# Reworked attention stage: double-buffered linked-maximum scan, leaky slope moved from ScalarE to VectorE, and in-place triple-buffered edge weights

A Trainium2 kernel in raw Bass, reviewed for correctness before it was run.

## The reference

~~~python
import numpy as np
import jax
import jax.numpy as jnp
def _softmax(x, axis=-1):
    return jax.nn.softmax(x, axis=axis)
def _gelu(x):
    return jax.nn.gelu(x, approximate=True)
def _silu(x):
    return jax.nn.silu(x)
def _sigmoid(x):
    return jax.nn.sigmoid(x)
def _layernorm(x, axis=-1, eps=1e-05):
    m = jnp.mean(x, axis=axis, keepdims=True)
    v = jnp.var(x, axis=axis, keepdims=True)
    return (x - m) / jnp.sqrt(v + eps)
def _scatter_add(tgt, idx, src, axis=0):
    return tgt.at[idx].add(src)
def _segment_sum(src, seg, n):
    return jax.ops.segment_sum(src, seg, n)
kernel_name = 'mk_gnn_resnorm_d2_gnn_r32_6052f0'
def setup_inputs(seed: int=0):
    np.random.seed(seed)
    _w = jnp.asarray
    def _rec_inputs():
        import jax
        import jax.numpy as jnp
        _gk = jax.random.key(seed)
        x = -0.0006008 + 1.001 * jax.random.normal(jax.random.fold_in(_gk, 1), (3125, 128), jnp.float32)
        _s = jax.random.randint(jax.random.fold_in(_gk, 2), (50000,), 0, 3125, jnp.int32)
        _d = jax.random.randint(jax.random.fold_in(_gk, 3), (50000,), 0, 3125, jnp.int32)
        _loop = jnp.arange(3125, dtype=jnp.int32)
        src = jnp.concatenate([_s, _d, _loop])
        dst = jnp.concatenate([_d, _s, _loop])
        _o = jnp.argsort(dst, stable=True)
        src = src[_o]
        dst = dst[_o]
        edge_attr_20 = jax.random.uniform(jax.random.fold_in(_gk, 12), (103125, 20), jnp.float32, 0.0, 1)
        edge_weight = jax.random.uniform(jax.random.fold_in(_gk, 14), (103125,), jnp.float32, 0.0, 0.999998)
        return (x, src, dst, edge_attr_20, edge_weight)
    x, src, dst, edge_attr_20, edge_weight = _rec_inputs()
    def _L0_gnn_setup():
        import jax, jax.numpy as jnp
        import numpy as np
        N_ATOMS = 625
        N_PAIRS = 20000
        N_BASIS = 128
        N_FILTERS = 128
        N_RBF = 20
        def ssp(v):
            return jax.nn.softplus(v) - jnp.log(2.0)
        key = jax.random.key(seed)
        ks = jax.random.split(key, 16)
        s = 0.05
        return {'x': jax.random.normal(ks[0], (N_ATOMS, N_BASIS), dtype=jnp.float32), 'f_ij': jax.random.uniform(ks[1], (N_PAIRS, N_RBF), dtype=jnp.float32), 'rcut_ij': jax.random.uniform(ks[2], (N_PAIRS,), dtype=jnp.float32), 'idx_i': jax.random.randint(ks[3], (N_PAIRS,), 0, N_ATOMS), 'idx_j': jax.random.randint(ks[4], (N_PAIRS,), 0, N_ATOMS), 'W_in': jax.random.normal(ks[5], (N_BASIS, N_FILTERS), dtype=jnp.float32) * s, 'b_in': jnp.zeros((N_FILTERS,), dtype=jnp.float32), 'Wf1': jax.random.normal(ks[6], (N_RBF, N_FILTERS), dtype=jnp.float32) * s, 'bf1': jnp.zeros((N_FILTERS,), dtype=jnp.float32), 'Wf2': jax.random.normal(ks[7], (N_FILTERS, N_FILTERS), dtype=jnp.float32) * s, 'bf2': jnp.zeros((N_FILTERS,), dtype=jnp.float32), 'Wo1': jax.random.normal(ks[8], (N_FILTERS, N_BASIS), dtype=jnp.float32) * s, 'bo1': jnp.zeros((N_BASIS,), dtype=jnp.float32), 'Wo2': jax.random.normal(ks[9], (N_BASIS, N_BASIS), dtype=jnp.float32) * s, 'bo2': jnp.zeros((N_BASIS,), dtype=jnp.float32)}
    _L0_gnn_all = _L0_gnn_setup()
    _L0_gnn_in = {k: v for k, v in _L0_gnn_all.items() if k in ('W_in', 'b_in', 'Wf1', 'bf1', 'Wf2', 'bf2', 'Wo1', 'bo1', 'Wo2', 'bo2')}
    del _L0_gnn_all
    def _L1_gnn_setup():
        import jax, jax.numpy as jnp
        import numpy as np
        N_NODES = 50000
        N_EDGES = 50000
        DIM = 128
        SLOPE = 0.2
        key = jax.random.key(seed)
        ks = jax.random.split(key, 9)
        indices = jax.random.randint(ks[0], (2, N_EDGES), 0, N_NODES)
        features = jax.random.normal(ks[1], (N_NODES, DIM), dtype=jnp.float32)
        W1_w = jax.random.normal(ks[2], (DIM, DIM), dtype=jnp.float32) * 0.05
        W1_b = jax.random.normal(ks[3], (DIM,), dtype=jnp.float32) * 0.05
        W2_w = jax.random.normal(ks[4], (DIM, DIM), dtype=jnp.float32) * 0.05
        W2_b = jax.random.normal(ks[5], (DIM,), dtype=jnp.float32) * 0.05
        Watt_w = jax.random.normal(ks[6], (DIM, DIM), dtype=jnp.float32) * 0.05
        Watt_b = jax.random.normal(ks[7], (DIM,), dtype=jnp.float32) * 0.05
        a = jax.random.normal(ks[8], (2 * DIM, 1), dtype=jnp.float32) * 0.05
        return {'indices': indices, 'features': features, 'num_nodes': N_NODES, 'W1_w': W1_w, 'W1_b': W1_b, 'W2_w': W2_w, 'W2_b': W2_b, 'Watt_w': Watt_w, 'Watt_b': Watt_b, 'a': a}
    _L1_gnn_all = _L1_gnn_setup()
    _L1_gnn_in = {k: v for k, v in _L1_gnn_all.items() if k in ('W1_w', 'W1_b', 'W2_w', 'W2_b', 'Watt_w', 'Watt_b', 'a')}
    del _L1_gnn_all
    return {'x': x, 'src': src, 'dst': dst, 'edge_attr_20': edge_attr_20, 'edge_weight': edge_weight, 'L0_gnn_W_in': _L0_gnn_in['W_in'], 'L0_gnn_b_in': _L0_gnn_in['b_in'], 'L0_gnn_Wf1': _L0_gnn_in['Wf1'], 'L0_gnn_bf1': _L0_gnn_in['bf1'], 'L0_gnn_Wf2': _L0_gnn_in['Wf2'], 'L0_gnn_bf2': _L0_gnn_in['bf2'], 'L0_gnn_Wo1': _L0_gnn_in['Wo1'], 'L0_gnn_bo1': _L0_gnn_in['bo1'], 'L0_gnn_Wo2': _L0_gnn_in['Wo2'], 'L0_gnn_bo2': _L0_gnn_in['bo2'], 'L1_gnn_W1_w': _L1_gnn_in['W1_w'], 'L1_gnn_W1_b': _L1_gnn_in['W1_b'], 'L1_gnn_W2_w': _L1_gnn_in['W2_w'], 'L1_gnn_W2_b': _L1_gnn_in['W2_b'], 'L1_gnn_Watt_w': _L1_gnn_in['Watt_w'], 'L1_gnn_Watt_b': _L1_gnn_in['Watt_b'], 'L1_gnn_a': _L1_gnn_in['a']}
def reference(x, src, dst, edge_attr_20, edge_weight, L0_gnn_W_in, L0_gnn_b_in, L0_gnn_Wf1, L0_gnn_bf1, L0_gnn_Wf2, L0_gnn_bf2, L0_gnn_Wo1, L0_gnn_bo1, L0_gnn_Wo2, L0_gnn_bo2, L1_gnn_W1_w, L1_gnn_W1_b, L1_gnn_W2_w, L1_gnn_W2_b, L1_gnn_Watt_w, L1_gnn_Watt_b, L1_gnn_a):
    import jax
    import jax.numpy as jnp
    def _L0_gnn_ref(x, f_ij, rcut_ij, idx_i, idx_j, W_in, b_in, Wf1, bf1, Wf2, bf2, Wo1, bo1, Wo2, bo2):
        import jax, jax.numpy as jnp
        import numpy as np
        N_ATOMS = 625
        N_PAIRS = 20000
        N_BASIS = 128
        N_FILTERS = 128
        N_RBF = 20
        def ssp(v):
            return jax.nn.softplus(v) - jnp.log(2.0)
        n_atoms = x.shape[0]
        h = x @ W_in + b_in
        Wij = ssp(f_ij @ Wf1 + bf1) @ Wf2 + bf2
        Wij = Wij * rcut_ij[:, None]
        x_ij = h[idx_j] * Wij
        agg = jax.ops.segment_sum(x_ij, idx_i, num_segments=n_atoms)
        out = ssp(agg @ Wo1 + bo1) @ Wo2 + bo2
        return out
    def _L1_gnn_ref(indices, features, num_nodes, W1_w, W1_b, W2_w, W2_b, Watt_w, Watt_b, a):
        import jax, jax.numpy as jnp
        import numpy as np
        N_NODES = 50000
        N_EDGES = 50000
        DIM = 128
        SLOPE = 0.2
        src, dst = (indices[0], indices[1])
        d = W1_w.shape[1]
        h_att = features @ Watt_w + Watt_b
        a1, a2 = (a[:d], a[d:])
        e = jax.nn.leaky_relu(h_att[src] @ a1 + h_att[dst] @ a2, SLOPE)
        e = e - jnp.max(e)
        exp_e = jnp.exp(e)
        denom = jax.ops.segment_sum(exp_e, dst, num_segments=num_nodes)
        alpha = exp_e / (denom[dst] + 1e-09)
        h_msg = features @ W1_w + W1_b
        weighted = h_msg[src] * alpha
        h_neigh = jax.ops.segment_sum(weighted, dst, num_segments=num_nodes)
        h_self = features
        sum_h = h_self + h_neigh
        prod_h = h_self * h_neigh
        return jax.nn.leaky_relu(sum_h + prod_h @ W2_w + W2_b, SLOPE)
    edge_index = jnp.stack([src, dst])
    x = _layernorm(x + _L0_gnn_ref(x, edge_attr_20, edge_weight, src, dst, L0_gnn_W_in, L0_gnn_b_in, L0_gnn_Wf1, L0_gnn_bf1, L0_gnn_Wf2, L0_gnn_bf2, L0_gnn_Wo1, L0_gnn_bo1, L0_gnn_Wo2, L0_gnn_bo2), axis=-1)
    x = _layernorm(x + _L1_gnn_ref(edge_index, x, 3125, L1_gnn_W1_w, L1_gnn_W1_b, L1_gnn_W2_w, L1_gnn_W2_b, L1_gnn_Watt_w, L1_gnn_Watt_b, L1_gnn_a), axis=-1)
    return x
_drawn_inputs = setup_inputs
def setup_inputs(seed=0):
    import zlib
    import numpy as np
    out = dict(_drawn_inputs(seed))
    spreads = {'L0_gnn_b_in': (0.0, 0.275),
     'L0_gnn_bf1': (0.0, 0.768),
     'L0_gnn_bf2': (0.0, 0.41),
     'L0_gnn_bo1': (0.0, 2.0),
     'L0_gnn_bo2': (0.0, 0.8)}
    factors = {'edge_attr_20': 8.0,
     'edge_weight': 3.139,
     'L0_gnn_Wf1': 4.096,
     'L0_gnn_Wf2': 3.863,
     'L1_gnn_Watt_w': 4.788,
     'L1_gnn_Watt_b': 200.0,
     'L1_gnn_a': 4.962}
    for name, (base, spread) in spreads.items():
        noise = np.random.default_rng([zlib.crc32(name.encode()), seed]).standard_normal(out[name].shape)
        drawn = base * np.exp(spread * noise) if base else spread * noise
        out[name] = jnp.asarray(drawn.astype(out[name].dtype))
    for name, factor in factors.items():
        out[name] = (out[name] * factor).astype(out[name].dtype)
    return out
~~~

## The kernel before

This version failed with a data race:

~~~text
RaceCondition: Single-core race (core 0)
WRITE(linked) without proper synchronization with prior op WRITE(linked) which is DVE instruction #3011, but this WRITE is only synchronized with DVE instructions through #3010.
Prior Instruction I-5987 : DVE TENSOR_TENSOR_REDUCE_MULT_MAX wait:S[gm]>=2 out=[dt.float32@linked_set:[[3150, 128], [1, 3150]], dt.float32@best_set:[[25, 128], [1, 1]]] in=[dt.uint8@mask_set:[[78750, 128], [1, 3150]], dt.float32@s2_pos_set:[[3150, 128], [1, 3150]], 0, 1] isa_opcode=174 verify=True op_name=TENSOR_TENSOR_REDUCE_MULT_MAX rd1_en=True subdim=0 shape=CustomDveShape.TTSS imm2=0.0 row=1 perf_max=0 stateful=False 
Current Instruction I-5988 : DVE TENSOR_TENSOR_REDUCE_MULT_MAX out=[dt.float32@linked_set:[[3150, 128], [1, 3150]], dt.float32@best_set+1:[[25, 128], [1, 1]]] in=[dt.uint8@mask_set+3150:[[78750, 128], [1, 3150]], dt.float32@s2_pos_set:[[3150, 128], [1, 3150]], 0, 1] isa_opcode=174 verify=True op_name=TENSOR_TENSOR_REDUCE_MULT_MAX rd1_en=True subdim=0 shape=CustomDveShape.TTSS imm2=0.0 row=1 perf_max=0 stateful=False 
~~~

Parts that the change does not touch are left out, as marked.

~~~python
from contextlib import ExitStack
import concourse.bass as bass
from concourse import mybir
F32 = mybir.dt.float32
BF16 = mybir.dt.bfloat16
I32 = mybir.dt.int32
I16 = mybir.dt.int16
U8 = mybir.dt.uint8
ALU = mybir.AluOpType
ACT = mybir.ActivationFunctionType
AX = mybir.AxisListType.X
P = 128
N, D = 3125, 128
NB = -(-N // P)
NP = NB * P
CB = 5
NC = NB // CB
CN = CB * P
Q = 126
QN = NB * Q
CQ = CB * Q
E, RBF = 103125, 20
WG = 1024
NG = -(-E // WG)
EP = NG * WG
NT = EP // P
HALF = 512
TQ = HALF // P
TG = WG // P
PAD_DST = 4095
TROWS = -(-(N + P) // P) * P
MR = D + 2
W = 6
KT = 3
NK = QN // W
NPAIR = NK * KT
NKT = Q // W
TP = NKT * KT
GB = 3
GP = GB * KT
KW = NB * W
OR = 3
SC = 7
MAXP = -(-SC * P // KT) - 1
CS_RUN, CS_UNDER, CS_PASSES = 10, 12, 17
ROUND = 8388608.0
HG = 5
HB = NB // HG
LN2 = 0.6931471805599453
EPS = 1e-5
SLOPE = 0.2
LOW = -1e30
def build(nc, a, out):
    ctx = ExitStack()
    with ctx:
        def sb(name, shape, dt=F32):
            return ctx.enter_context(nc.sbuf_tensor(name, shape, dt))
        def sem(name):
            return ctx.enter_context(nc.semaphore(name))
        def sems(name, n):
            return [sem(f"{name}{k}") for k in range(n)]
        def dram(name, shape, dt=F32):
            return nc.dram_tensor(name, shape, dt).ap()
# ... lines 64 to 71 left out
        ps_v = ctx.enter_context(nc.psum_tensor("ps_v", [P, 2, 512], F32))
        ps_wh = ctx.enter_context(nc.psum_tensor("ps_wh", [P, 2, 2, 512], F32))
        ps_d = ctx.enter_context(nc.psum_tensor("ps_d", [P, 2, 512], F32))
# ... lines 75 to 137 left out
        with ExitStack() as prep:
            def tmp(name, shape, dt=F32):
                return prep.enter_context(nc.sbuf_tensor(name, shape, dt))
# ... lines 141 to 202 left out
            CONST_LOADS = [
# ... lines 204 to 212 left out
            def _(act):
# ... lines 214 to 220 left out
                for c in range(NC):
                    act.wait_ge(h_mm, c + 1)
                    nc.scalar.activation(h3[:, c * CB:(c + 1) * CB, 0:D],
                                         ps_v_flat[:, 0:CN].rearrange("p (b d) -> p b d", d=D),
                                         ACT.Copy).then_inc(h_hi, 1)
                    act.wait_ge(h_rest, c + 1)
                    nc.scalar.activation(h3[:, c * CB:(c + 1) * CB, D:2 * D], h_left[:, :, :],
                                         ACT.Copy).then_inc(h_mid, 1)
            @block.gpsimd
            def _(pool):
                nc.gpsimd.memset(ident[:], 0.0).then_inc(pool_made, 1)
                nc.gpsimd.memset(ltri[:], 1.0).then_inc(pool_made, 1)
                pool.wait_ge(pool_made, 2)
# ... lines 234 to 273 left out
            def _(dve):
                done = [0]
                def link(ins):
                    done[0] += 1
                    ins.then_inc(small, 1)
                    dve.wait_ge(small, done[0])
                link(nc.vector.memset(ones_row[:], 1.0))
                nc.vector.memset(lo_in[:], N - 1).then_inc(range_fill, 1)
# ... lines 282 to 345 left out
        with ExitStack() as conv:
            def tmp(name, shape, dt=F32):
                return conv.enter_context(nc.sbuf_tensor(name, shape, dt))
# ... lines 349 to 415 left out
            def _(pe):
                n_win = value(pe, ctrl[0:1, NG:NG + 1], NB, 1)
                def hidden(i, j):
                    pe.wait_ge(f_in[j], (i + 1) * 16)
                    need(pe, filt_done[j], i)
                    nc.tensor.matmul(ps_v[:, j, :], wf1[:], f_t[:, j, :], start=True, stop=True).then_inc(v_done[j], 1)
                def filter_and_h(i, j):
                    need(pe, x_done[j], i)
# ... lines 424 to 471 left out
            def _(act):
                def softplus(i, j):
                    n = i * 2 + j + 1
                    act.wait_ge(v_done[j], i + 1)
                    nc.scalar.activation(sp_abs[:], ps_v[:, j, :], ACT.Abs).then_inc(abs_done, 1)
                    act.wait_ge(abs_done, n)
                    nc.scalar.activation(sp_exp[:], sp_abs[:], ACT.Exp, scale=-1.0).then_inc(exp_done, 1)
                    act.wait_ge(exp_done, n)
                    need(act, filt_done[j], i)
                    nc.scalar.activation(sp_log[:, j, :], sp_exp[:], ACT.Ln, bias=1.0).then_inc(log_done[j], 1)
                def copy_h(i, j):
                    act.wait_ge(wh_done[j], i + 1)
                    need(act, x_done[j], i)
                    nc.scalar.activation(h_edge[:, j, :, :].rearrange("p (k q) d -> p k (q d)", k=2),
                                         ps_wh[:, j, :, 2 * D:4 * D], ACT.Copy).then_inc(h_copied[j], 1)
                def copy_rows(i, j):
                    act.wait_ge(d_done[j], i + 1)
                    for q in range(TQ):
                        need(act, added[j][q], i * 16)
                    nc.scalar.activation(rows_out[:, j, :, :].rearrange("p q d -> p (q d)"), ps_d[:, j, :],
                                         ACT.Copy).then_inc(out_done[j], 1)
                def steps(i, first, last):
                    for j in range(2):
# ... lines 495 to 510 left out
            def _(dve):
# ... lines 512 to 520 left out
                def filters(i, j):
                    dve.wait_ge(log_done[j], i + 1)
                    need(dve, wh_done[j], i)
                    nc.vector.scalar_tensor_tensor(filt[:, j, :], ps_v[:, j, :], 0.0, sp_log[:, j, :], ALU.max,
                                                   ALU.add).then_inc(filt_done[j], 1)
                def rows(i, j):
                    dve.wait_ge(src_in[j], (i + 1) * 16)
                    need(dve, d_done[j], i)
                    for q in range(TQ):
                        t = i * TG + j * TQ + q
                        ins = nc.vector.scalar_tensor_tensor(same[:, j, q, :], src_bc[:, j, q * P:(q + 1) * P],
                                                             src_f[:, bass.ds(t, 1)], ltri[:], ALU.is_equal,
                                                             ALU.mult, accum_out=count[:, j, q:q + 1])
                    ins.then_inc(same_done[j], 1)
                    dve.wait_ge(same_done[j], i + 1)
                    nc.vector.scalar_tensor_tensor(row_f[:, j, :], count[:, j, :], 1.0,
                                                   src_less_trash[:, bass.ds(i * TG + j * TQ, TQ)], ALU.is_equal,
                                                   ALU.mult).then_inc(row_part[j], 1)
                    dve.wait_ge(row_part[j], i + 1)
                    for q in range(TQ):
                        need(dve, added[j][q], i * 16)
                    nc.vector.tensor_scalar(row_i[:, j, :], row_f[:, j, :], trash[:, 0:1], None,
                                            ALU.add).then_inc(row_done[j], 1)
                def products(i, j):
                    dve.wait_ge(h_copied[j], i + 1)
                    for q in range(TQ):
                        t = i * TG + j * TQ + q
                        ins = nc.vector.scalar_tensor_tensor(x_edge[:, j, q, :],
                                                             ps_wh[:, j, q // 2, q % 2 * D:(q % 2 + 1) * D],
                                                             w_col[:, bass.ds(t, 1)], h_edge[:, j, q, :], ALU.mult,
                                                             ALU.mult)
                    ins.then_inc(x_done[j], 1)
                def steps(i, last):
# ... lines 554 to 570 left out
            def _(pool):
                def step(i, j):
                    pool.wait_ge(out_done[j], i + 1)
                    pool.wait_ge(row_done[j], i + 1)
                    for q in range(TQ):
# ... lines 576 to 580 left out
                        pool.indirect_dma_start(sum_table[q], bass.IndirectOffsetOnAxis(row_i[:, j, q:q + 1], 0),
                                                rows_out[:, j, q, :], None,
                                                compute_op=ALU.add).then_inc(added[j][q], 16)
                step(0, 0)
                step(0, 1)
                with pool.Fori(1, NG) as i:
                    step(i, 0)
                    step(i, 1)
                for j in range(2):
                    for q in range(TQ):
                        pool.wait_ge(added[j][q], NG * 16)
        room = sb("room", [P, 2, NP])
        x1 = room[:, 0, :].rearrange("p (b d) -> p b d", d=D)
        x1_t = room[:, 1, :]
        loan = sb("loan", [P, QN + NB * MR])
        s2_b = loan[:, 0:QN]
        msg_sb = loan[:, QN:QN + NB * MR].rearrange("p (b m) -> p b m", m=MR)
        neg_gmax = sb("neg_gmax", [P, 1])
        ln_var = sb("ln_var", [P, NB])
        ln_mean = sb("ln_mean", [P, NB])
        ln_std = sb("ln_std", [P, NB])
        ln_rstd = sb("ln_rstd", [P, NB])
        c_tab = dram("c_tab", [NB, P, NB, Q])
        cnt = ctx.enter_context(ExitStack())
        def carry(name, shape, dt=F32):
            return cnt.enter_context(nc.sbuf_tensor(name, shape, dt))
        key_part = carry("key_part", [P, 3, SC, P], BF16)
        lo_part = carry("lo_part", [P, SC, P], BF16)
        blk_key = carry("blk_key", [P, NK])
        tid = carry("tid", [P, SC])
        iota_lo = carry("iota_lo", [P, P], BF16)
        iota_key = carry("iota_key", [P, KW], BF16)
        passes = carry("passes", [1, 1], I32)
        tile_of = carry("tile_of", [P, NK, KT], I16)
        with ExitStack() as ranges:
            def tmp(name, shape, dt=F32):
                return ranges.enter_context(nc.sbuf_tensor(name, shape, dt))
# ... lines 618 to 671 left out
            def _(dve):
                done = [0]
                def link(ins):
                    done[0] += 1
                    ins.then_inc(cs, 1)
                    dve.wait_ge(cs, done[0])
                dve.wait_ge(e7_in, 32)
                dve.wait_ge(made, 7)
# ... lines 680 to 763 left out
            def _(act):
                act.wait_ge(range_mm, 1)
                nc.scalar.activation(upto[:, 0:NK // 2 + 1], ps_d[:, 0, 0:NK // 2 + 1], ACT.Copy)
                nc.scalar.activation(upto[:, NK // 2 + 1:NK], ps_d[:, 1, 0:NK // 2], ACT.Copy).then_inc(upto_sb, 1)
        mask = cnt.enter_context(nc.sbuf_tensor("mask", [P, NB, QN], U8))
        with ExitStack() as count:
            def tmp(name, shape, dt=F32):
                return count.enter_context(nc.sbuf_tensor(name, shape, dt))
# ... lines 772 to 796 left out
            TGR = NKT // GB
            BANKS = [(0, 7), (7, 14), (14, 21), (21, 25)]
# ... lines 799 to 806 left out
            def counted(o):
                return o.rearrange("p (b h d) -> p b h d", h=NB, d=W)
            def pairs(pe, done):
                for k, (t0, t1) in enumerate(BANKS):
                    o = slice(t0 * TP, t1 * TP)
# ... lines 812 to 816 left out
                    for c in range(SC):
                        mm = nc.tensor.matmul(lo_bank(k)[:, 0:n], lo_part[:, c, :], pick[:, c, o], start=c == 0,
                                              stop=c == SC - 1)
                    mm.then_inc(done, 1)
            def keys(k):
                t0, t1 = BANKS[k]
# ... lines 823 to 854 left out
            def _(sp):
# ... lines 856 to 861 left out
                with sp.If(n_pass > 1):
                    sp.wait_ge(c_mask, NB)
                    with sp.Fori(1, n_pass) as k:
                        sp.wait_ge(l_key, k * len(BANKS))
                        with sp.Fori(0, NB) as t:
                            at = k * NB + t
# ... lines 868 to 874 left out
            def _(pool):
                for t in range(NB):
                    pool.wait_ge(c_sb, (t + 1) * TGR)
                    nc.gpsimd.tensor_scalar(mask[:, :, t * Q:(t + 1) * Q], stage[:, t % 2, :, :], 1.0, 0.0, ALU.min,
                                            ALU.max).then_inc(c_mask, 1)
                n_pass = value(pool, passes[0:1, 0:1], MAXP + 1, 1)
                with pool.If(n_pass > 1):
                    with pool.Fori(1, n_pass) as k:
                        with pool.Fori(0, NB) as t:
                            at = k * NB + t
                            pool.wait_ge(l_add, at * TGR + (1 - NB) * TGR)
                            nc.gpsimd.tensor_scalar(mask[:, :, bass.ds(t * Q, Q)], stage[:, 0, :, :], 1.0, 0.0, ALU.min,
                                                    ALU.max).then_inc(l_mask, 1)
            @block.vector
            def _(dve):
# ... lines 890 to 893 left out
                for k in range(len(BANKS)):
                    dve.wait_ge(pair_mm, k + 1)
                    keys(k).then_inc(keyed, 1)
                dve.wait_ge(keyed, len(BANKS))
                dve.wait_ge(lo_sb, len(BANKS))
                for g in range(NB * TGR):
                    if g >= OR:
# ... lines 901 to 903 left out
                with dve.If(n_pass > 1):
                    dve.wait_ge(c_mm, NB * TGR)
                    dve.wait_ge(c_sb, NB * TGR)
                    with dve.Fori(1, n_pass) as k:
# ... lines 908 to 913 left out
                        ins.then_inc(l_pick, 1)
                        dve.wait_ge(l_pair, k * len(BANKS))
                        for b in range(len(BANKS)):
                            keys(b).then_inc(l_key, 1)
                        dve.wait_ge(l_key, k * len(BANKS))
                        dve.wait_ge(l_lo, k * len(BANKS))
                        with dve.Fori(0, NB) as t:
                            at = k * NB + t
# ... lines 922 to 929 left out
            def _(pe):
                pe.wait_ge(pick_done, 1)
                pairs(pe, pair_mm)
                pe.wait_ge(lo_sb, len(BANKS))
                for g in range(NB * TGR):
                    pe.wait_ge(oh_done, g + 1)
# ... lines 936 to 939 left out
                with pe.If(n_pass > 1):
                    pe.wait_ge(c_sb, NB * TGR)
                    with pe.Fori(1, n_pass) as k:
                        pe.wait_ge(l_pick, k * 2)
                        pairs(pe, l_pair)
                        pe.wait_ge(l_lo, k * len(BANKS))
                        with pe.Fori(0, NB) as t:
                            for g in range(TGR):
# ... lines 948 to 950 left out
            def _(act):
# ... lines 952 to 954 left out
                for t in range(NB):
# ... lines 956 to 958 left out
                    for g in range(TGR):
                        n = t * TGR + g
                        act.wait_ge(c_mm, n + 1)
                        nc.scalar.activation(cells(t % 2, g * GB * W), counted(count_bank(n)), ACT.Copy).then_inc(c_sb, 1)
                n_pass = value(act, passes[0:1, 0:1], MAXP + 1, 1)
                with act.If(n_pass > 1):
                    with act.Fori(1, n_pass) as k:
                        act.wait_ge(l_pair, k * len(BANKS))
                        for b in range(len(BANKS)):
                            los(b).then_inc(l_lo, 1)
        def stats(dve, src, st, mv, c, stat_done, aggr_done):
# ... lines 970 to 978 left out
            return nc.vector.tensor_scalar(ln_var[0:Q, c * CB:(c + 1) * CB], mv[:, :, 1], EPS, None, ALU.add)
        def slots(flat, rows, width):
            return flat[0:rows, 0:CB * P].rearrange("p (b n) -> p b n", n=P)[:, :, 0:width]
        with ExitStack() as nodes:
            def tmp(name, shape, dt=F32):
                return nodes.enter_context(nc.sbuf_tensor(name, shape, dt))
# ... lines 985 to 1020 left out
            def _(sp):
                whole = N // Q
                sp.dma_start(x1[0:Q, :, :], a["x_rows"][0:QN, :].rearrange("(b p) d -> p b d", p=Q)).then_inc(x_in, 16)
                for c in range(NC):
                    need(sp, agg_mm, c)
# ... lines 1026 to 1030 left out
            def _(pool):
                nc.gpsimd.memset(x1_t[:, QN:NP], 0.0).then_inc(xt_zero, 1)
            @block.tensor
            def _(pe):
# ... lines 1035 to 1055 left out
                for c in range(NC):
# ... lines 1057 to 1064 left out
                    for k in range(2):
                        mm = nc.tensor.matmul(ps_d[:, k, 0:CQ // 2], wa2b[:],
                                              x1_t[:, c * CQ + k * (CQ // 2):c * CQ + (k + 1) * (CQ // 2)],
                                              start=True, stop=True)
                    mm.then_inc(s2_mm, 1)
                pe.wait_ge(xt_zero, 1)
                for c in range(NC):
                    if c >= 2:
                        pe.wait_ge(msg_done, c - 1)
                    for b in range(CB):
                        o = ps_wh[:, c % 2, b // 3, b % 3 * MR:(b % 3 + 1) * MR]
                        nc.tensor.matmul(o, x1_t[:, (c * CB + b) * P:(c * CB + b + 1) * P], w1x[:], start=True,
                                         stop=False)
# ... lines 1078 to 1080 left out
            def _(act):
                for c in range(NC):
                    act.wait_ge(o1_mm, c + 1)
                    need(act, o1_sp, c)
                    nc.scalar.activation(n_abs[:, :, :], ps_wh[:, 0, :, 0:CQ // 2], ACT.Abs,
                                         bias=bo1[:, 0:1]).then_inc(o1_abs, 1)
                    act.wait_ge(o1_abs, c + 1)
                    nc.scalar.activation(n_exp[:, :, :], n_abs[:, :, :], ACT.Exp, scale=-1.0).then_inc(o1_exp, 1)
                    act.wait_ge(o1_exp, c + 1)
                    nc.scalar.activation(n_log[:, :, :], n_exp[:, :, :], ACT.Ln, bias=1.0).then_inc(o1_log, 1)
                act.wait_ge(var_done, NC)
                nc.scalar.activation(ln_std[0:Q, :], ln_var[0:Q, :], ACT.Sqrt).then_inc(std_done, 1)
                for c in range(NC):
                    act.wait_ge(xt_mm, c + 1)
                    nc.scalar.activation(x1_t[:, c * CQ:(c + 1) * CQ].rearrange("p (b n) -> p b n", n=Q),
                                         slots(ps_v_flat, P, Q), ACT.Copy).then_inc(xt_done, 1)
                for c in range(NC):
                    act.wait_ge(msg_mm, c + 1)
                    nc.scalar.activation(msg_sb[:, c * CB:c * CB + 3, :].rearrange("p b d -> p (b d)"),
                                         ps_wh[:, c % 2, 0, 0:3 * MR], ACT.Copy)
                    nc.scalar.activation(msg_sb[:, c * CB + 3:(c + 1) * CB, :].rearrange("p b d -> p (b d)"),
                                         ps_wh[:, c % 2, 1, 0:2 * MR], ACT.Copy).then_inc(msg_done, 1)
            @block.vector
            def _(dve):
                dve.wait_ge(x_in, 16)
                for c in range(NC):
# ... lines 1107 to 1110 left out
                    dve.wait_ge(o1_abs, c + 1)
                    nc.vector.tensor_scalar(n_pos[:, :, :], ps_wh[:, 0, :, 0:CQ // 2], bo1[:, 0:1], 0.0, ALU.add,
                                            ALU.max).then_inc(o1_pos, 1)
                    dve.wait_ge(o1_pos, c + 1)
                    dve.wait_ge(o1_log, c + 1)
# ... lines 1116 to 1119 left out
                    xs = x1[0:Q, c * CB:(c + 1) * CB, :]
                    nc.vector.tensor_tensor(xs, ps_d_flat[0:Q, 0:CB * P].rearrange("p (b d) -> p b d", d=D), xs,
                                            ALU.add).then_inc(z_sum, 1)
                    dve.wait_ge(z_sum, c + 1)
# ... lines 1124 to 1127 left out
                for c in range(NC):
                    for b in range(CB):
                        k = c * CB + b
                        ins = nc.vector.tensor_scalar(x1[0:Q, k, :], x1[0:Q, k, :], ln_mean[0:Q, k:k + 1],
                                                      ln_rstd[0:Q, k:k + 1], ALU.subtract, ALU.mult)
                    ins.then_inc(x1_done, 1)
                    dve.wait_ge(s2_mm, c + 1)
                    nc.vector.tensor_copy(s2_b[:, c * CQ:(c + 1) * CQ].rearrange("p (k n) -> p k n", k=2),
                                          ps_d[:, :, 0:CQ // 2]).then_inc(s2_done, 1)
        with ExitStack() as peak:
            def tmp(name, shape, dt=F32):
                return peak.enter_context(nc.sbuf_tensor(name, shape, dt))
            s2_low = tmp("s2_low", [P, 1])
            low_less = tmp("low_less", [P, 1])
            s2_pos = tmp("s2_pos", [P, QN])
            linked = tmp("linked", [P, QN])
            best = tmp("best", [P, NB])
            none_low = tmp("none_low", [P, NB])
            raised = tmp("raised", [P, NB])
            cand = tmp("cand", [P, NB])
            cand_max = tmp("cand_max", [P, 1])
            all_max = tmp("all_max", [1, 1])
            top_e = tmp("top_e", [P, 1])
            top_neg = tmp("top_neg", [P, 1])
            gm = sem("gm")
            turned = sem("turned")
            spread = sem("spread")
            block = peak.enter_context(nc.Block())
            @block.vector
            def _(dve):
                done = [0]
                def link(ins):
                    done[0] += 1
                    ins.then_inc(gm, 1)
                    dve.wait_ge(gm, done[0])
                link(nc.vector.tensor_reduce(s2_low[:], s2_b[:], AX, ALU.min))
                nc.vector.tensor_scalar(low_less[:], s2_low[:], -1.0, None, ALU.add)
                link(nc.vector.tensor_scalar(s2_pos[:], s2_b[:], s2_low[:, 0:1], 1.0, ALU.subtract, ALU.add))
                for h in range(NB):
                    ins = nc.vector.tensor_tensor_reduce(linked[:], mask[:, h, :], s2_pos[:], 1.0, 0.0, ALU.mult,
                                                         ALU.max, best[:, h:h + 1])
                link(ins)
                nc.vector.tensor_scalar(none_low[:], best[:], 0.5, LOW, ALU.is_lt, ALU.mult)
                link(nc.vector.scalar_tensor_tensor(raised[:], best[:], low_less[:, 0:1], msg_sb[:, :, MR - 1], ALU.add,
                                                    ALU.add))
                link(nc.vector.tensor_tensor(cand[:], raised[:], none_low[:], ALU.add))
                link(nc.vector.tensor_reduce(cand_max[:], cand[:], AX, ALU.max))
                dve.wait_ge(turned, 1)
                link(nc.vector.tensor_reduce(all_max[:], ps_v[0:1, 0, 0:P], AX, ALU.max))
                dve.wait_ge(spread, 1)
                link(nc.vector.tensor_copy(top_e[:], ps_v[:, 1, 0:1]))
                link(nc.vector.tensor_scalar(top_neg[:], top_e[:], -SLOPE, None, ALU.mult))
                link(nc.vector.scalar_tensor_tensor(neg_gmax[:], top_e[:], -1.0, top_neg[:], ALU.mult, ALU.min))
                assert done[0] == 10
            @block.tensor
            def _(pe):
                pe.wait_ge(gm, 6)
                nc.tensor.matmul(ps_v[0:1, 0, 0:P], cand_max[:], ident[:], start=True, stop=True).then_inc(turned, 1)
                pe.wait_ge(gm, 7)
                nc.tensor.matmul(ps_v[:, 1, 0:1], ones_row[:, 0:P], all_max[:], start=True, stop=True).then_inc(spread, 1)
        cnt.close()
        with ExitStack() as last:
            def tmp(name, shape, dt=F32):
                return last.enter_context(nc.sbuf_tensor(name, shape, dt))
            c_in = tmp("c_in", [P, 3, CB, HG, Q])
            expo = tmp("expo", [P, 2, CB, HG, Q])
            wgt = tmp("wgt", [P, 2, CB, HG, Q])
            denom = tmp("denom", [Q, CB])
            inv = tmp("inv", [Q, CB])
            neigh = tmp("neigh", [Q, CB, D])
            prod = tmp("prod", [P, CQ])
            total = tmp("total", [P, CQ])
            steep = tmp("steep", [Q, CB, D])
            y = tmp("y", [Q, NB, D])
            st = tmp("st2", [Q, CB, 6])
            mv = tmp("mv2", [Q, CB, 2])
            c_here = sems("c_here", 3)
            z_done = sem("z_done")
            e_done = sem("e_done")
            w_done = sem("w_done")
            a_used = sem("a_used")
            den_done = sem("den_done")
            inv_done = sem("inv_done")
            neigh_done = sem("neigh_done")
            nt_mm = sem("nt_mm")
            mix_done = sem("mix_done")
            y_mm = sem("y_mm")
            steep_done = sem("steep_done")
            y_done = sem("y_done")
            stat_done = sem("stat2_done")
            aggr_done = sem("aggr2_done")
            var_done = sem("var2_done")
            std_done = sem("std2_done")
            rstd_done = sem("rstd2_done")
            norm_done = sem("norm_done")
            stored = sem("stored")
            UNITS = [(c, h) for c in range(NC) for h in range(HB)]
            def num(c, b, n):
                return ps_wh[0:Q, c % 2, b // 3, b % 3 * MR:b % 3 * MR + n]
            block = last.enter_context(nc.Block())
            @block.sync
            def _(sp):
                whole = N // Q
                for n, (c, h) in enumerate(UNITS):
                    if n >= 3:
                        sp.wait_ge(w_done, n - 2)
                    sp.dma_start(c_in[:, n % 3, :, :, :],
                                 c_tab[c * CB:(c + 1) * CB, :, h * HG:(h + 1) * HG, :].rearrange("t p h n -> p t h n")
                                 ).then_inc(c_here[n % 3], 16)
                for c in range(NC):
                    sp.wait_ge(norm_done, c + 1)
                    n = min(CB, whole - c * CB)
                    sp.dma_start(out[c * CQ:c * CQ + n * Q, :].rearrange("(b p) d -> p b d", p=Q),
                                 y[:, c * CB:c * CB + n, :]).then_inc(stored, 16)
                sp.dma_start(out[whole * Q:N, :], y[0:N - whole * Q, whole, :]).then_inc(stored, 16)
                sp.wait_ge(stored, (NC + 1) * 16)
            @block.scalar
            def _(act):
                def slope(c):
                    act.wait_ge(y_mm, c + 1)
                    need(act, y_done, c)
                    nc.scalar.activation(steep[:, :, :], ps_d_flat[0:Q, 0:CB * P].rearrange("p (b d) -> p b d", d=D),
                                         ACT.Prelu, alpha=SLOPE).then_inc(steep_done, 1)
                for n, (c, h) in enumerate(UNITS):
                    if n >= 2:
                        act.wait_ge(w_done, n - 1)
                    for k in range(HG):
                        z = nc.scalar.activation(expo[:, n % 2, :, k, :],
                                                 s2_b[:, c * CQ:(c + 1) * CQ].rearrange("p (t n) -> p t n", n=Q),
                                                 ACT.Prelu, bias=msg_sb[:, h * HG + k, MR - 1:MR], alpha=SLOPE)
                    z.then_inc(z_done, 1)
                    act.wait_ge(z_done, n + 1)
                    flat = expo[:, n % 2, :, :, :].rearrange("p t h n -> p (t h n)")
                    nc.scalar.activation(flat, flat, ACT.Exp, bias=neg_gmax[:, 0:1]).then_inc(e_done, 1)
                    if c and h == 2:
                        slope(c - 1)
                slope(NC - 1)
                act.wait_ge(var_done, NC)
                nc.scalar.activation(ln_std[0:Q, :], ln_var[0:Q, :], ACT.Sqrt).then_inc(std_done, 1)
            @block.vector
            def _(dve):
                def average(c):
                    dve.wait_ge(a_used, (c + 1) * HB)
                    for k, n in ((0, 3), (1, 2)):
                        dens = ps_wh[0:Q, c % 2, k, 0:n * MR].rearrange("p (b m) -> p b m", m=MR)[:, :, D]
                        ins = nc.vector.tensor_scalar(denom[:, k * 3:k * 3 + n], dens, 1e-9, None, ALU.add)
                    ins.then_inc(den_done, 1)
                    dve.wait_ge(den_done, c + 1)
                    nc.vector.reciprocal(inv[:], denom[:]).then_inc(inv_done, 1)
                    dve.wait_ge(inv_done, c + 1)
                    need(dve, nt_mm, c)
                    for b in range(CB):
                        ins = nc.vector.tensor_scalar(neigh[:, b, :], num(c, b, D), inv[:, b:b + 1], None, ALU.mult)
                    ins.then_inc(neigh_done, 1)
                def mix(c):
                    dve.wait_ge(nt_mm, c + 1)
                    need(dve, y_mm, c)
                    x = x1_t[:, c * CQ:(c + 1) * CQ].rearrange("p (b n) -> p b n", n=Q)
                    nc.vector.tensor_tensor(prod[:].rearrange("p (b n) -> p b n", n=Q), slots(ps_v_flat, P, Q), x,
                                            ALU.mult)
                    nc.vector.tensor_tensor(total[:].rearrange("p (b n) -> p b n", n=Q), slots(ps_v_flat, P, Q), x,
                                            ALU.add).then_inc(mix_done, 1)
                def finish_rows(c):
                    dve.wait_ge(steep_done, c + 1)
                    nc.vector.tensor_tensor(y[:, c * CB:(c + 1) * CB, :], steep[:, :, :],
                                            x1[0:Q, c * CB:(c + 1) * CB, :], ALU.add).then_inc(y_done, 1)
                    dve.wait_ge(y_done, c + 1)
                    stats(dve, y, st, mv, c, stat_done, aggr_done).then_inc(var_done, 1)
                for n, (c, h) in enumerate(UNITS):
                    dve.wait_ge(c_here[n % 3], (n // 3 + 1) * 16)
                    dve.wait_ge(e_done, n + 1)
                    if n >= 2:
                        dve.wait_ge(a_used, n - 1)
                    nc.vector.scalar_tensor_tensor(wgt[:, n % 2, :, :, :].rearrange("p t h n -> p (t h n)"),
                                                   expo[:, n % 2, :, :, :].rearrange("p t h n -> p (t h n)"), 1.0,
                                                   c_in[:, n % 3, :, :, :].rearrange("p t h n -> p (t h n)"), ALU.min,
                                                   ALU.mult).then_inc(w_done, 1)
                    if c and h == 1:
                        average(c - 1)
                    if c and h == 2:
                        mix(c - 1)
                    if c and h == 3:
                        finish_rows(c - 1)
                average(NC - 1)
                mix(NC - 1)
                finish_rows(NC - 1)
                dve.wait_ge(std_done, 1)
                nc.vector.reciprocal(ln_rstd[0:Q, :], ln_std[0:Q, :]).then_inc(rstd_done, 1)
                dve.wait_ge(rstd_done, 1)
                for c in range(NC):
                    for b in range(CB):
                        k = c * CB + b
                        ins = nc.vector.tensor_scalar(y[:, k, :], y[:, k, :], ln_mean[0:Q, k:k + 1],
                                                      ln_rstd[0:Q, k:k + 1], ALU.subtract, ALU.mult)
                    ins.then_inc(norm_done, 1)
            @block.tensor
            def _(pe):
                def turn(c):
                    pe.wait_ge(neigh_done, c + 1)
                    need(pe, mix_done, c)
                    for b in range(CB):
                        mm = nc.tensor.matmul(ps_v_flat[:, b * P:b * P + Q], neigh[:, b, :], ident[0:Q, 0:Q], start=True,
                                              stop=True)
                    mm.then_inc(nt_mm, 1)
                def output(c):
                    pe.wait_ge(mix_done, c + 1)
                    need(pe, steep_done, c)
                    for b in range(CB):
                        o = ps_d_flat[0:Q, b * P:(b + 1) * P]
                        nc.tensor.matmul(o, prod[:, b * Q:(b + 1) * Q], w2[:], start=True, stop=False)
                        nc.tensor.matmul(o, total[:, b * Q:(b + 1) * Q], ident[:], start=False, stop=False)
                        mm = nc.tensor.matmul(o, ones_row[:, 0:Q], b2[:], start=False, stop=True)
                    mm.then_inc(y_mm, 1)
                for n, (c, h) in enumerate(UNITS):
                    pe.wait_ge(w_done, n + 1)
                    if h == 0 and c >= 2:
                        pe.wait_ge(neigh_done, c - 1)
                    for k in range(HG):
                        for b in range(CB):
                            mm = nc.tensor.matmul(num(c, b, D + 1), wgt[:, n % 2, b, k, :], msg_sb[:, h * HG + k, 0:D + 1],
                                                  start=h == 0 and k == 0 and b % 3 == 0, stop=h == HB - 1 and k == HG - 1,
                                                  skip_group_check=True)
                    mm.then_inc(a_used, 1)
                    if c and h == 1:
                        turn(c - 1)
                    if c and h == 2:
                        output(c - 1)
                turn(NC - 1)
                output(NC - 1)
def kernel(**inputs):
    import numpy as np
    import concourse.bacc as bacc
    from concourse.bass_utils import run_bass_kernel_spmd
    get = {k: np.asarray(v) for k, v in inputs.items()}
    pad = EP - E
# ... lines 1363 to 1383 left out
    args = {k: nc.dram_tensor("in_" + k, v.shape, mybir.dt.from_np(v.dtype), kind="ExternalInput").ap()
            for k, v in arrays.items()}
    out = nc.dram_tensor("out", (N, D), F32, kind="ExternalOutput").ap()
# ... lines 1387 to 1389 left out
~~~

## The change

The change orders the 25 linked-maximum reductions by giving their elementwise output two bf16 slots and a semaphore of its own. It also replaces the two Prelu uses. The leaky ReLU of `s1 + s2` becomes `max(s2, SLOPE*s2 + (SLOPE-1)*s1)` on VectorE, and `s1 - gmax` is folded into the bias of the Exp. `expo` disappears: each unit is bent, exponentiated and multiplied by its counts in place in one of three `wgt` slots, with VectorE bending one unit ahead. The output slope becomes a scaled Copy on ScalarE followed by a VectorE max.

~~~diff
--- before.py
+++ after.py
@@ -595,8 +595,10 @@
         loan = sb("loan", [P, QN + NB * MR])
         s2_b = loan[:, 0:QN]
         msg_sb = loan[:, QN:QN + NB * MR].rearrange("p (b m) -> p b m", m=MR)
         neg_gmax = sb("neg_gmax", [P, 1])
+        s1_less = sb("s1_less", [P, NB])
+        s1_back = sb("s1_back", [P, NB])
         ln_var = sb("ln_var", [P, NB])
         ln_mean = sb("ln_mean", [P, NB])
         ln_std = sb("ln_std", [P, NB])
         ln_rstd = sb("ln_rstd", [P, NB])
@@ -1139,9 +1141,9 @@
                 return peak.enter_context(nc.sbuf_tensor(name, shape, dt))
             s2_low = tmp("s2_low", [P, 1])
             low_less = tmp("low_less", [P, 1])
             s2_pos = tmp("s2_pos", [P, QN])
-            linked = tmp("linked", [P, QN])
+            linked = tmp("linked", [P, 2, QN], BF16)
             best = tmp("best", [P, NB])
             none_low = tmp("none_low", [P, NB])
             raised = tmp("raised", [P, NB])
             cand = tmp("cand", [P, NB])
@@ -1149,8 +1151,9 @@
             all_max = tmp("all_max", [1, 1])
             top_e = tmp("top_e", [P, 1])
             top_neg = tmp("top_neg", [P, 1])
             gm = sem("gm")
+            linked_done = sem("linked_done")
             turned = sem("turned")
             spread = sem("spread")
             block = peak.enter_context(nc.Block())
             @block.vector
@@ -1163,11 +1166,13 @@
                 link(nc.vector.tensor_reduce(s2_low[:], s2_b[:], AX, ALU.min))
                 nc.vector.tensor_scalar(low_less[:], s2_low[:], -1.0, None, ALU.add)
                 link(nc.vector.tensor_scalar(s2_pos[:], s2_b[:], s2_low[:, 0:1], 1.0, ALU.subtract, ALU.add))
                 for h in range(NB):
-                    ins = nc.vector.tensor_tensor_reduce(linked[:], mask[:, h, :], s2_pos[:], 1.0, 0.0, ALU.mult,
-                                                         ALU.max, best[:, h:h + 1])
-                link(ins)
+                    if h >= 2:
+                        dve.wait_ge(linked_done, h - 1)
+                    ins = nc.vector.tensor_tensor_reduce(linked[:, h % 2, :], mask[:, h, :], s2_pos[:], 1.0, 0.0, ALU.mult,
+                                                         ALU.max, best[:, h:h + 1]).then_inc(linked_done, 1)
+                dve.wait_ge(linked_done, NB)
                 nc.vector.tensor_scalar(none_low[:], best[:], 0.5, LOW, ALU.is_lt, ALU.mult)
                 link(nc.vector.scalar_tensor_tensor(raised[:], best[:], low_less[:, 0:1], msg_sb[:, :, MR - 1], ALU.add,
                                                     ALU.add))
                 link(nc.vector.tensor_tensor(cand[:], raised[:], none_low[:], ALU.add))
@@ -1177,32 +1182,36 @@
                 dve.wait_ge(spread, 1)
                 link(nc.vector.tensor_copy(top_e[:], ps_v[:, 1, 0:1]))
                 link(nc.vector.tensor_scalar(top_neg[:], top_e[:], -SLOPE, None, ALU.mult))
                 link(nc.vector.scalar_tensor_tensor(neg_gmax[:], top_e[:], -1.0, top_neg[:], ALU.mult, ALU.min))
-                assert done[0] == 10
+                nc.vector.tensor_scalar(s1_less[:], msg_sb[:, :, MR - 1], neg_gmax[:, 0:1], None, ALU.add)
+                nc.vector.tensor_scalar(s1_back[:], msg_sb[:, :, MR - 1], SLOPE - 1.0, None, ALU.mult)
+                assert done[0] == 9
             @block.tensor
             def _(pe):
+                pe.wait_ge(gm, 5)
+                nc.tensor.matmul(ps_v[0:1, 0, 0:P], cand_max[:], ident[:], start=True, stop=True).then_inc(turned, 1)
                 pe.wait_ge(gm, 6)
-                nc.tensor.matmul(ps_v[0:1, 0, 0:P], cand_max[:], ident[:], start=True, stop=True).then_inc(turned, 1)
-                pe.wait_ge(gm, 7)
                 nc.tensor.matmul(ps_v[:, 1, 0:1], ones_row[:, 0:P], all_max[:], start=True, stop=True).then_inc(spread, 1)
         cnt.close()
         with ExitStack() as last:
             def tmp(name, shape, dt=F32):
                 return last.enter_context(nc.sbuf_tensor(name, shape, dt))
             c_in = tmp("c_in", [P, 3, CB, HG, Q])
-            expo = tmp("expo", [P, 2, CB, HG, Q])
-            wgt = tmp("wgt", [P, 2, CB, HG, Q])
+            s2_slope = tmp("s2_slope", [P, QN])
+            wgt = tmp("wgt", [P, 3, CB, HG, Q])
             denom = tmp("denom", [Q, CB])
             inv = tmp("inv", [Q, CB])
             neigh = tmp("neigh", [Q, CB, D])
             prod = tmp("prod", [P, CQ])
             total = tmp("total", [P, CQ])
+            sloped = tmp("sloped", [Q, CB, D])
             steep = tmp("steep", [Q, CB, D])
             y = tmp("y", [Q, NB, D])
             st = tmp("st2", [Q, CB, 6])
             mv = tmp("mv2", [Q, CB, 2])
             c_here = sems("c_here", 3)
+            sloped_s2 = sem("sloped_s2")
             z_done = sem("z_done")
             e_done = sem("e_done")
             w_done = sem("w_done")
             a_used = sem("a_used")
@@ -1211,8 +1220,9 @@
             neigh_done = sem("neigh_done")
             nt_mm = sem("nt_mm")
             mix_done = sem("mix_done")
             y_mm = sem("y_mm")
+            slope_done = sem("slope_done")
             steep_done = sem("steep_done")
             y_done = sem("y_done")
             stat_done = sem("stat2_done")
             aggr_done = sem("aggr2_done")
@@ -1244,22 +1254,17 @@
             @block.scalar
             def _(act):
                 def slope(c):
                     act.wait_ge(y_mm, c + 1)
-                    need(act, y_done, c)
-                    nc.scalar.activation(steep[:, :, :], ps_d_flat[0:Q, 0:CB * P].rearrange("p (b d) -> p b d", d=D),
-                                         ACT.Prelu, alpha=SLOPE).then_inc(steep_done, 1)
+                    need(act, steep_done, c)
+                    nc.scalar.activation(sloped[:, :, :], ps_d_flat[0:Q, 0:CB * P].rearrange("p (b d) -> p b d", d=D),
+                                         ACT.Copy, scale=SLOPE).then_inc(slope_done, 1)
                 for n, (c, h) in enumerate(UNITS):
-                    if n >= 2:
-                        act.wait_ge(w_done, n - 1)
+                    act.wait_ge(z_done, n + 1)
                     for k in range(HG):
-                        z = nc.scalar.activation(expo[:, n % 2, :, k, :],
-                                                 s2_b[:, c * CQ:(c + 1) * CQ].rearrange("p (t n) -> p t n", n=Q),
-                                                 ACT.Prelu, bias=msg_sb[:, h * HG + k, MR - 1:MR], alpha=SLOPE)
-                    z.then_inc(z_done, 1)
-                    act.wait_ge(z_done, n + 1)
-                    flat = expo[:, n % 2, :, :, :].rearrange("p t h n -> p (t h n)")
-                    nc.scalar.activation(flat, flat, ACT.Exp, bias=neg_gmax[:, 0:1]).then_inc(e_done, 1)
+                        e = nc.scalar.activation(wgt[:, n % 3, :, k, :], wgt[:, n % 3, :, k, :], ACT.Exp,
+                                                 bias=s1_less[:, h * HG + k:h * HG + k + 1])
+                    e.then_inc(e_done, 1)
                     if c and h == 2:
                         slope(c - 1)
                 slope(NC - 1)
                 act.wait_ge(var_done, NC)
@@ -1287,22 +1292,39 @@
                                             ALU.mult)
                     nc.vector.tensor_tensor(total[:].rearrange("p (b n) -> p b n", n=Q), slots(ps_v_flat, P, Q), x,
                                             ALU.add).then_inc(mix_done, 1)
                 def finish_rows(c):
+                    dve.wait_ge(slope_done, c + 1)
+                    need(dve, y_done, c)
+                    nc.vector.tensor_tensor(steep[:, :, :], ps_d_flat[0:Q, 0:CB * P].rearrange("p (b d) -> p b d", d=D),
+                                            sloped[:, :, :], ALU.max).then_inc(steep_done, 1)
                     dve.wait_ge(steep_done, c + 1)
                     nc.vector.tensor_tensor(y[:, c * CB:(c + 1) * CB, :], steep[:, :, :],
                                             x1[0:Q, c * CB:(c + 1) * CB, :], ALU.add).then_inc(y_done, 1)
                     dve.wait_ge(y_done, c + 1)
                     stats(dve, y, st, mv, c, stat_done, aggr_done).then_inc(var_done, 1)
+                def bend(n):
+                    c, h = UNITS[n]
+                    if n >= 3:
+                        dve.wait_ge(a_used, n - 2)
+                    for k in range(HG):
+                        ins = nc.vector.scalar_tensor_tensor(
+                            wgt[:, n % 3, :, k, :],
+                            s2_slope[:, c * CQ:(c + 1) * CQ].rearrange("p (t n) -> p t n", n=Q),
+                            s1_back[:, h * HG + k:h * HG + k + 1],
+                            s2_b[:, c * CQ:(c + 1) * CQ].rearrange("p (t n) -> p t n", n=Q), ALU.add, ALU.max)
+                    ins.then_inc(z_done, 1)
+                nc.vector.tensor_scalar(s2_slope[:], s2_b, SLOPE, None, ALU.mult).then_inc(sloped_s2, 1)
+                dve.wait_ge(sloped_s2, 1)
+                bend(0)
                 for n, (c, h) in enumerate(UNITS):
+                    if n + 1 < len(UNITS):
+                        bend(n + 1)
                     dve.wait_ge(c_here[n % 3], (n // 3 + 1) * 16)
                     dve.wait_ge(e_done, n + 1)
-                    if n >= 2:
-                        dve.wait_ge(a_used, n - 1)
-                    nc.vector.scalar_tensor_tensor(wgt[:, n % 2, :, :, :].rearrange("p t h n -> p (t h n)"),
-                                                   expo[:, n % 2, :, :, :].rearrange("p t h n -> p (t h n)"), 1.0,
-                                                   c_in[:, n % 3, :, :, :].rearrange("p t h n -> p (t h n)"), ALU.min,
-                                                   ALU.mult).then_inc(w_done, 1)
+                    w = wgt[:, n % 3, :, :, :].rearrange("p t h n -> p (t h n)")
+                    nc.vector.scalar_tensor_tensor(w, w, 1.0, c_in[:, n % 3, :, :, :].rearrange("p t h n -> p (t h n)"),
+                                                   ALU.min, ALU.mult).then_inc(w_done, 1)
                     if c and h == 1:
                         average(c - 1)
                     if c and h == 2:
                         mix(c - 1)
@@ -1343,9 +1365,9 @@
                     if h == 0 and c >= 2:
                         pe.wait_ge(neigh_done, c - 1)
                     for k in range(HG):
                         for b in range(CB):
-                            mm = nc.tensor.matmul(num(c, b, D + 1), wgt[:, n % 2, b, k, :], msg_sb[:, h * HG + k, 0:D + 1],
+                            mm = nc.tensor.matmul(num(c, b, D + 1), wgt[:, n % 3, b, k, :], msg_sb[:, h * HG + k, 0:D + 1],
                                                   start=h == 0 and k == 0 and b % 3 == 0, stop=h == HB - 1 and k == HG - 1,
                                                   skip_group_check=True)
                     mm.then_inc(a_used, 1)
                     if c and h == 1:
~~~

## The check

The check is the build for the chip, then a run in the instruction-level simulator with its race detector on. The run must end, and the outputs must be finite and agree with the reference within bounds. The ways it can end:

A. it passes
B. a data race: two accesses to the same memory (SBUF, PSUM or DRAM) that nothing orders, a PSUM bank conflict among them
C. a semaphore race: a wait that different increments can meet, or an increment or clear that is not ordered with a wait and can change what the wait sees
D. deadlock or hang: instructions wait on each other for ever, whether the build finds the cycle, the simulator stops, or the run times out
E. NaN or inf turns up in an output or on the way
F. wrong values: finite, but they differ from the reference by more than the check allows
G. a read of memory that was never written or still holds another tile's data, or an access out of bounds
H. the build refuses the kernel: no space, an operand or instruction that the hardware rules do not allow, or a check of the builder such as low-precision accumulation
I. the chip stops the program with an error

## The review, before the run

**`linked`, the reported race.** Trip h writes `linked[:, h % 2, :]`, and from h = 2 it first waits `linked_done >= h - 1`. VectorE makes every increment in order, so that value means trip h-2 is complete, and trip h-2 is the last writer of the slot. The `best` columns are disjoint. `dve.wait_ge(linked_done, NB)` covers all 25 before `best` is read. `low_less` is retired by the later `gm >= 2` wait, and `none_low` by the link on `raised`.

**`gm` counts.** The links are s2_low 1, s2_pos 2, raised 3, cand 4, cand_max 5, all_max 6, top_e 7, top_neg 8, neg_gmax 9. The assert of 9 and TensorE's waits at 5 and 6 match.

**`s1_less`, `s1_back`.** `s1_less` reads `neg_gmax` after the wait on 9. Neither write carries an increment; ScalarE and VectorE read them in the next block. This relies on the end of a Block. The earlier run already relied on that: no visible line waits for the last `s2_b` copy or the last `msg_sb` copy, yet `peak` read `s2_b` and the run went on to the `linked` race.

**`wgt`, three slots.**
- `bend(n)` waits `a_used >= n - 2` for n >= 3, so TensorE has finished unit n-3. The earlier multiply and Exp are ordered through `w_done` and `e_done`.
- ScalarE waits `z_done >= n + 1`. The increment sits on the last of five bends.
- The multiply waits `e_done >= n + 1`, and TensorE waits `w_done >= n + 1`. TensorE's index also became `n % 3`.
- `c_in` keeps its three slots, and its `w_done` wait still means the multiply has read it.

**Deadlock.** In trip n VectorE runs `bend(n+1)`, which needs TensorE through unit n-2; that multiply was issued two trips earlier. `a_used` is incremented before `turn` or `output`. ScalarE's `slope(c-1)` after unit (c,2) needs `output(c-1)`, which needs `mix(c-1)` from VectorE's trip (c,2). VectorE's trip (c,3) can therefore wait for ScalarE's (c,3). `finish_rows(c-1)` comes after that and needs `slope_done >= c`. The tail calls follow the same order.

**`sloped`, `steep`, `ps_d`.** ScalarE reads `ps_d` after `y_mm`, and VectorE reads it after `slope_done`, so the two never read the bank together. `output(c)` waits `steep_done >= c`, which implies both reads are over. `slope(c)` waits the same before it overwrites `sloped`. `steep` is guarded by `need(dve, y_done, c)`. The max takes one PSUM and one SBUF input, within the rule on the Trainium skill's "PSUM — Partial Sum Buffer" page that a VectorE instruction may take at most one tensor input from PSUM.

**Unchanged users.** `inv` is overwritten in `average(c)` only after `mix(c-1)` waited `nt_mm >= c`, which implies `neigh_done`. `prod`, `total`, `ps_v` and `ps_wh` keep their guards.

**Algebra and numerics.** leaky(z) - s1 = max(s2, SLOPE*s2 + (SLOPE-1)*s1) for z = s1 + s2. Adding `s1_less = s1 + neg_gmax` restores the exponent. At magnitudes of tens the extra fp32 rounding is a few 1e-6, far below any visible error. `max(v, 0.2 v)` is the output slope. A bf16 `linked` is only the discarded elementwise result; `best` stays fp32. Even a slightly rounded maximum would mostly cancel between numerator and denominator.

**Space.** `linked` stays 12,600 bytes per partition. In `last`, 50,400 bytes of `expo` and `wgt` become 52,960 of `s2_slope`, `wgt` and `sloped`, after the 78,750-byte `mask` is released. The two new persistent tensors add 200 bytes of data. They also live through the count stage, where the mask is held and the free space is not visible. Three more semaphores are small against the 256 on the core, of which some are reserved.

**Least trust.** The bf16 output of `tensor_tensor_reduce` deserves the least, should the builder object to a narrow output on a reducing instruction. The two unincremented writes before the block boundary come next.

Chances: A 0.80, B 0.06, C 0.01, D 0.02, E 0.01, F 0.04, G 0.01, H 0.04, I 0.01.

Forecast: A

## The result

The version passed the check.

## Why

**`linked` is where the earlier run decides.** Its message sets a write of `best_set` with `mask_set` against a write of `best_set+1` with `mask_set+3150`. Since `QN` is 25 × 126 = 3150, these are trips h = 0 and h = 1. Both wrote the same `linked`, and VectorE was "only synchronized with DVE instructions through #3010". So the detector does not take program order on VectorE as ordering two writes.

Now h = 0 and h = 1 use different slots. From h = 2 on, `dve.wait_ge(linked_done, h - 1)` asks for one increment at h = 2, which is trip 0, the last user of that slot. With `h - 2` the wait at h = 2 would be for zero, and the same race would return two trips later. `dve.wait_ge(linked_done, NB)` then covers all 25 columns of `best`.

**The `gm` numbers follow the lost link.** Removing `link(ins)` leaves nine links: `cand_max` is the fifth and `all_max` the sixth. TensorE waits for 5 and 6. An unchanged wait for 6 before the first matmul would have hung: the sixth link comes after `dve.wait_ge(turned, 1)`, and that matmul raises `turned`.

**`wgt` has three writing steps in a row, the last two in place, and then TensorE as its last reader.**
- VectorE bends, ScalarE exponentiates in place after `act.wait_ge(z_done, n + 1)`, VectorE multiplies after `dve.wait_ge(e_done, n + 1)`, and TensorE reads after `w_done`.
- `bend(n)` reuses the slot of unit n-3 and waits `dve.wait_ge(a_used, n - 2)`, which counts units 0 to n-3.
- A wait for `n - 3` would let it overwrite weights still being read. A matmul left at `n % 2` would first read the wrong slot at unit 2.
- `bend(n + 1)` runs before the multiply of unit n. It needs TensorE only through unit n-2, whose multiply is already issued, so running ahead closes no cycle.

**`ps_d` gained a second reader.** ScalarE's scaled Copy reads it after `y_mm`; VectorE's max reads it after `dve.wait_ge(slope_done, c + 1)`. TensorE's `need(pe, steep_done, c)` was kept, and `steep_done` now comes from the later reader. `slope_done` alone would not cover VectorE's read. Here `pe.wait_ge(mix_done, c + 1)` in `output(c)` covers it too: VectorE waits for `steep_done >= c` in `finish_rows(c - 1)` before it issues `mix(c)`. `need(act, steep_done, c)` protects `sloped` in the same way.

**The algebra holds.** leaky(z) is max(z, 0.2z). With z = s1 + s2, subtracting s1 gives max(s2, 0.2·s2 − 0.8·s1). `s1_back` carries `SLOPE - 1.0`, and `s1_less` puts s1 − gmax back in the Exp bias. A factor of `SLOPE` alone would have given wrong values.

**`s1_less` and `s1_back` have no increment and are read in the next block.** The earlier run already read `s2_b` in `peak`, though no VectorE line after its last copy waits for that copy, and the first reported race was on `linked`. That fits an ordering at the end of a Block. These two tensors have a second cover, by the reasoning the review used for `low_less`: `dve.wait_ge(sloped_s2, 1)` waits for a later VectorE instruction before `bend(0)` reads `s1_back`, and ScalarE reads `s1_less` after its wait on `z_done`.

**Not settled.** The bodies of `need` and of the Block exit are not printed. Whether the maximum in `best` is taken before or after rounding to bf16 is not shown; the pass says only that any error stayed within bounds. No variant of the new version with one of these waits removed was run.

## On a chip

A chip run is still open: the page "VectorE: DVE Perf Modes" of the Trainium skill records stale same-engine reads where no semaphore stands between two instructions, so the handover of `s1_less` and `s1_back`, which is covered by a wait on a later VectorE instruction and not on the writes themselves, deserves a chip test. How the maximum is rounded beside a bf16 output is not shown by what was run here.

## The review in hindsight

The forecast was right. The deciding step was counting instead of trusting the new semaphore: "that value means trip h-2 is complete, and trip h-2 is the last writer of the slot". The `a_used >= n - 2` count and the order of `steep_done` after both `ps_d` readers were worked out the same way. Using the earlier run as evidence for the block boundary was sound for `s2_b`. It proves less for `msg_sb`, which the old `peak` block first read after the reported race. The review also said that the handover of `s1_less` and `s1_back` relies on the end of a Block; it overlooked that the wait on `sloped_s2` comes after both writes and before their first reads.

One gap lies in the numerics. The review says "Even a slightly rounded maximum would mostly cancel between numerator and denominator". A common shift does cancel, apart from the 1e-9 added to the sum, but the multiply first applies `ALU.min` with 1.0. If rounding put the maximum too low, the largest weights would be clipped to 1 and would not cancel. The argument needed `best` not to come out too low, and for its accuracy the review gave its fp32 dtype alone. "At magnitudes of tens" was likewise not derived from the inputs. Neither gap changed the result.

## What to carry to other kernels

When a race report names two writes of one scratch buffer by the same engine, one remedy is to give the buffer slots and a wait that names the last user of the slot; check the number at the first trip that reuses it. When a link is removed from a counted chain, recount every wait on that semaphore, on every engine. When a PSUM bank gains a second reader on another engine, check that the two reads are ordered against each other and that the next writer comes after both. Before arguing that an error in a softmax shift cancels, look for a clamp between the Exp and the sum.
